# A change to a kernel

A Trainium2 kernel in raw Bass. Each change is traced through the code before it is run; then its result is given, and at the end why.

## The inputs

The reference program's inputs, by name, type and shape:

~~~text
x: float32 [2, 512, 512]
ctx_512: float32 [2, 1024, 128]
g_xattn: float32 [1]
g_ffn: float32 [1]
L0_xattn_Wq: float32 [2048, 512]
L0_xattn_w_kc_q: float32 [16, 128, 384]
L0_xattn_w_kc_kv: float32 [16, 128, 128]
L0_xattn_W_qr: float32 [16, 384, 64]
L0_xattn_W_kr: float32 [16, 128, 64]
L0_xattn_Wo: float32 [512, 2048]
L0_ffn_w1: float32 [2048, 512]
L0_ffn_g1: float32 [512]
L0_ffn_w2: float32 [2048, 512]
L0_ffn_g2: float32 [512]
L0_ffn_w3: float32 [512, 2048]
L0_ffn_g3: float32 [2048]
~~~

## The kernel

This version passes the check below. Parts that the changes do not touch are left out, as marked.

~~~python
from contextlib import ExitStack
import numpy as np
import concourse.bass as bass
from concourse import mybir
ALU = mybir.AluOpType
ACT = mybir.ActivationFunctionType
F32 = mybir.dt.float32
F32R = mybir.dt.float32r
BF16 = mybir.dt.bfloat16
FP8 = mybir.dt.float8e4
I32 = mybir.dt.int32
AX_X = mybir.AxisListType.X
P = 128
BATCH, SEQ, DIM = 2, 512, 512
LCTX, DC = 1024, 128
HEADS, HK, DCQ, R = 16, 128, 384, 64
FF = 2048
TOK = BATCH * SEQ
TT = TOK // P
ST = SEQ // P
LT = LCTX // P
DT = DIM // P
QT = DCQ // P
PAIRS = HEADS // 2
UNITS = 2 * HEADS
NF = 512
WPARTS = 4
WHALF = FF // 2
LN_EPS = 1e-05
RMS_EPS = 1e-08
QMAX = 127.0
MAGIC = 1.5 * 2.0 ** 23
ATANH_HALF = 0.5493061443340549
SCORE_STEP = {0: 0, 1: 1, 3: 2, 4: 3}
EXP_STEP = {s + 1: t for s, t in SCORE_STEP.items()}
INV_STEP = {s + 2: t for s, t in SCORE_STEP.items()}
# ... lines 37 to 47 stand in the diff
    def wanted(task):
        before = task[:2] == ("out", 1)
        behind = task[0] in ("m", "a") or task == ("q", 0) or task[0] == "k" and task[1] < 2
        return not (first and before or last and behind)
    return {c: task for c, task in SIDE[w].items() if wanted(task)}
PROLOGUE_TASKS = [("m",), ("a",), ("k", 0, 0), ("k", 0, 1), ("q", 0), ("k", 1, 0), ("k", 1, 1)]
def orders(first, last):
    seq = [t for w in range(4) for _, t in sorted(side_tasks(w, first, last).items())]
    skip = ST if first else 0
    return {t: i + skip for i, t in enumerate(seq)}
ORDER = {"first": orders(True, False), "mid": orders(False, False), "last": orders(False, True)}
SIDE_PER_PAIR = len(ORDER["mid"])
SIDE_BASE = len(PROLOGUE_TASKS) - ST
# ... lines 61 to 64 left out
def side_index(p, variant, task):
    return SIDE_PER_PAIR * p + (SIDE_BASE + ORDER[variant][task])
# ... lines 67 to 70 left out
def sides_until(p, variant, w, c):
# ... lines 72 to 75 left out
    count = sum(s <= c or v < w for v in range(w + 1) for s in side_tasks(v, variant == "first", variant == "last"))
# ... lines 77 to 81 left out
def build(nc, A):
    with ExitStack() as ctx:
        def sb(name, shape, dt=F32):
            return ctx.enter_context(nc.sbuf_tensor(name, shape, dt))
# ... lines 86 to 89 left out
        ident = sb("ident", [P, P])
        x_sb = sb("x_sb", [P, TT, DIM])
        small = sb("small", [P, 256])
        wq8 = sb("wq8", [P, 3 * WPARTS, FF], FP8)
        E = sb("E", [P, 2, ST, LCTX])
        w_sum = small[:, 0:24]
        w_tot = small[:, 24:48]
        w_mean = small[:, 48:51]
        w_thr = small[:, 51:54]
        w_nthr = small[:, 54:57]
        g_raw = small[:, 57:59]
        g_tanh = small[:, 59:61]
        negmax = small[:, 64:72]
        rowsum = small[:, 72:80]
        rowinv = small[:, 80:88]
        ln_mv = small[:, 96:112].rearrange("p (t c) -> p t c", c=2)
        ln_rstd = small[:, 112:120]
# ... lines 107 to 112 stand in the diff
        xnT = sa("xnT", [P, DT, TOK])
        kvT_hi = sa("kvT_hi", [P, BATCH, LCTX], F32R)
        kvT_lo = sa("kvT_lo", [P, BATCH, LCTX], F32R)
        kv_hi = sa("kv_hi", [P, BATCH, LT, DC], F32R)
        kv_lo = sa("kv_lo", [P, BATCH, LT, DC], F32R)
# ... lines 118 to 127 left out
        b_lo = sa("b_lo", [P, 2, DIM], F32R)
        wk_hi = sa("wk_hi", [P, 2, 2, R], F32R)
        wk_lo = sa("wk_lo", [P, 2, 2, R], F32R)
        wq_s = sa("wq_s", [P, 2, DIM])
        wkcq_s = sa("wkcq_s", [P, 2, QT, HK])
        wqr_s = sa("wqr_s", [P, 2, QT, R])
        wkv_s = sa("wkv_s", [P, 2, DC])
        wkr_s = sa("wkr_s", [P, 2, R])
        wo_s = sa("wo_s", [P, 2, DIM])
        w_stage = sa("w_stage", [P, 2, WHALF])
# ... lines 138 to 158 stand in the diff
        y_fac = fs[:, 32:36]
        y_deq = fs[:, 36:40]
        h_ms = fs[:, 40:42]
        h_rms = fs[:, 42:44]
        h_am4 = fs[:, 44:52]
        h_am = fs[:, 52:54]
# ... lines 165 to 178 stand in the diff
        ps_et, ps_side = ps_b[:, 0:2, :], ps_b[:, 2, :]
        ps_s4 = ps_s[:, :, :].rearrange("p a (b c) -> p (a b) c", c=NF)
        xn = E[:, 1, :, :].rearrange("p a b -> p (a b)").rearrange("p (t d) -> p t d", d=DIM)
        E0 = E[:, 0, :, :].rearrange("p a b -> p (a b)")
# ... lines 183 to 186 left out
        ld_qw, ld_kr, ld_bw, ld_g = (sem(n) for n in ("ld_qw", "ld_kr", "ld_bw", "ld_g"))
# ... lines 188 to 193 left out
        side_done, side_hi, side_freed = sem("side_done"), sem("side_hi"), sem("side_freed")
# ... lines 195 to 197 left out
        et_done, ethi_done, et_split, pv_done, ctxhi_done, ctx_done = (
            sem(n) for n in ("et_done", "ethi_done", "et_split", "pv_done", "ctxhi_done", "ctx_done"))
        pool_passed, pe_passed = sem("pool_passed"), sem("pe_passed")
        w_taken, w_total, thr_chain, w_neg_ready, w_tern_ready = (
            sem(n) for n in ("w_taken", "w_total", "thr_chain", "w_neg_ready", "w_tern_ready"))
# ... lines 203 to 207 left out
        LAST_SIDE = SIDE_PER_PAIR * 7 + SIDE_BASE + len(ORDER["last"])
# ... lines 209 to 219 left out
        y_ready, yg_ready, yam_ready, yms_ready, yms_scaled, yrms_ready, yfac_chain, q12_ready, ydeq_ready = (
            sem(n) for n in ("y_ready", "yg_ready", "yam_ready", "yms_ready", "yms_scaled", "yrms_ready",
                             "yfac_chain", "q12_ready", "ydeq_ready"))
        t12_done, q12T_ready, gate_done, up_done, sil_done, h_done, hg_done, ham_ready = (
            sem(n) for n in ("t12_done", "q12T_ready", "gate_done", "up_done", "sil_done", "h_done", "hg_done",
                             "ham_ready"))
        hms_ready, hms_scaled, hrms_ready, hfac_chain, hround_done, q3_ready, t3_done, et_free = (
            sem(n) for n in ("hms_ready", "hms_scaled", "hrms_ready", "hfac_chain", "hround_done", "q3_ready",
                             "t3_done", "et_free"))
        hdeq_ready = sem("hdeq_ready")
        mm3_done, side_read, stored, ffn_chain, atanh_dve, atanh_act, ln2_var, ln2_done, ln2_bias = (
            sem(n) for n in ("mm3_done", "side_read", "stored", "ffn_chain", "atanh_dve", "atanh_act", "ln2_var",
                             "ln2_done", "ln2_bias"))
        HC = FF // NF
        HCH = 4
# ... lines 235 to 242 stand in the diff
                for k in (0, 1):
                    step(2 * j + k, k, mm=True, norm=True, turn=True, quant=True, out=True)
            step(6, 0, mm=True, turn=True, quant=True, out=True)
# ... lines 246 to 280 stand in the diff
                        if c == 0 and not (isinstance(t, int) and t < 2):
                            pool.wait_ge(q3_ready, t - 1)
                        pool.wait_ge(h_done, 4 * t + (c + 1))
                        nc.gpsimd.tensor_tensor(hg[:, k, cols], h_f[:, k, cols], g3[:, cols], ALU.mult).then_inc(hg_done, 1)
# ... lines 285 to 294 stand in the diff
                    if mm:
                        cols = slice(c * NF, (c + 1) * NF)
                        pe.wait_ge(q12T_ready, t + 1)
                        if not (isinstance(t, int) and t == 0 and c < 2):
                            pe.wait_ge(h_done, 4 * t + (c - 1))
                        pe.sem_inc(pe_passed, 1)
                        for i, done in ((0, gate_done), (1, up_done)):
                            for d in range(DT):
# ... lines 303 to 312 stand in the diff
                        last.then_inc(t12_done, 1)
                    if out and c in T3_AT:
                        a = T3_AT.index(c)
                        if a == 0:
                            pe.wait_ge(q3_ready, t - 1)
                        pe.wait_ge(et_free, 2 * t + (a - 5 + ET_FREE0))
# ... lines 319 to 324 stand in the diff
                    pe.sem_inc(pe_passed, 1)
                    for f in range(FF // P):
                        last = nc.tensor.matmul(ps_side, q3T[:, k, f, :], wq8[:, 2 * DT + f // 4, (f % 4) * NF:(f % 4 + 1) * NF],
# ... lines 328 to 347 stand in the diff
                            act.wait_ge(ydeq_ready, t + 1)
                        act.wait_ge(gate_done, 4 * t + (c + 1))
# ... lines 350 to 363 stand in the diff
                        copy_act(q3T[:, k, 8 * a:8 * a + 8, :].rearrange("p c s -> p (c s)"), t3[:, a, :]).then_inc(et_free, 1)
                if quant:
                    act.wait_ge(hfac_chain, HCH * t)
                    nc.scalar.activation(hg[:, 1 - k, :], hg[:, 1 - k, :], ACT.Identity, bias=magic,
                                         scale=h_fac[:, 1 - k:2 - k]).then_inc(hround_done, 1)
                if mm:
# ... lines 370 to 412 stand in the diff
                    cols = slice(c * NF, (c + 1) * NF)
                    if c == 0 and not (isinstance(t, int) and t < 2):
                        dve.wait_ge(hms_ready, t - 1)
                        dve.wait_ge(hg_done, 4 * t - 4)
                    dve.wait_ge(up_done, 4 * t + (c + 1))
                    dve.wait_ge(sil_done, 4 * t + (c + 1))
                    nc.vector.scalar_tensor_tensor(h_f[:, k, cols], ps_s4[:, 2 + c % 2, :], y_deq[:, 2 * k + 1:2 * k + 2],
                                                   sil[:, c % 2, :], ALU.mult, ALU.mult).then_inc(h_done, 1)
                def chunk_max(c):
# ... lines 422 to 461 stand in the diff
                if quant:
                    dve.wait_ge(hrms_ready, t)
# ... lines 464 to 486 stand in the diff
                if mm:
                    chunk_max(3)
                if out:
                    dve.wait_ge(mm3_done, t - 1)
                    dve.wait_ge(hdeq_ready, t - 1)
                    x = x_tile(t - 2)
                    nc.vector.scalar_tensor_tensor(x, ps_side, h_deq[:, k:k + 1], x, ALU.mult, ALU.add).then_inc(side_read, 1)
            ffn_steps(step, dve.Fori)
        def load_qw(sp, p):
            sp.dma_start(wq_s[:, :, :], A["wq"][bass.ds(p, 1)].rearrange("o h k d -> k (o h) d")).then_inc(ld_qw, 16)
            sp.dma_start(wkcq_s[:, :, :, :], A["wkcqT"][bass.ds(p, 1)].rearrange("o q h t k -> q (o h) t k")).then_inc(ld_qw, 16)
            sp.dma_start(wqr_s[:, :, :, :], A["wqr"][bass.ds(p, 1)].rearrange("o q h t r -> q (o h) t r")).then_inc(ld_qw, 16)
        def load_kr(sp, p):
            sp.dma_start(wkr_s[:, :, :], A["wkr"][bass.ds(p, 1)].rearrange("o h d r -> d (o h) r")).then_inc(ld_kr, 16)
        def sp_pair(sp, p, variant, part):
            if variant != "last":
                sp.wait_ge(side_done, 2 if is0(p) else SIDE_PER_PAIR * p + (SIDE_BASE - SIDE_PER_PAIR + ORDER["mid"][("a",)] + 1))
                load_qw(sp, p + 1)
                sp.wait_ge(wk_ready, 2 * p + 2)
                load_kr(sp, p + 1)
            if not is0(p):
                sp.wait_ge(side_done, SIDE_PER_PAIR * p + (SIDE_BASE - SIDE_PER_PAIR + ORDER["mid"][("b", 1)] + 1))
            sp.dma_start(wkv_s[:, :, :], A["wkv"][bass.ds(p, 1)].rearrange("o h k d -> k (o h) d")).then_inc(ld_bw, 16)
            sp.dma_start(wo_s[:, :, :], A["woT"][bass.ds(p, 1)].rearrange("o h k d -> k (o h) d")).then_inc(ld_bw, 16)
            for g in range(6):
                if not (is0(p) and g < 2):
                    sp.wait_ge(w_taken, 6 * p + (g - 1))
# ... lines 514 to 538 left out
        def pool_pair(pool, p, last=False):
# ... lines 540 to 557 left out
        def side_matmuls(pe, p, variant, task, into, at=None):
# ... lines 559 to 575 left out
            elif kind == "k":
# ... lines 577 to 583 left out
                cols = slice(j * NF, (j + 1) * NF)
# ... lines 585 to 601 left out
            else:
                _, b, s = task
                pe.wait_ge(ctx_done, 4 * p + 2 if b == 0 else 4 * p)
                cols = slice(s * P, (s + 1) * P)
# ... lines 606 to 610 left out
        def score_matmuls(pe, p, w, t):
# ... lines 612 to 615 left out
            for j in range(2):
                cols = slice(j * NF, (j + 1) * NF)
# ... lines 618 to 659 left out
        def pe_last_out(pe, s):
            if s == 0:
                pe.wait_ge(et_split, LT * UNITS)
                pe.wait_ge(ctx_done, UNITS)
            if s == 3:
                pe.wait_ge(side_freed, LAST_SIDE + 1)
            into = ps_b[:, s % 3, :]
            cols = slice(s * P, (s + 1) * P)
            for h in range(2):
                nc.tensor.matmul(into, ctx_hi[:, h, cols], b_hi[:, h, :], start=(h == 0), stop=False)
                nc.tensor.matmul(into, ctx_lo[:, h, cols], b_hi[:, h, :], start=False, stop=False)
                last = nc.tensor.matmul(into, ctx_hi[:, h, cols], b_lo[:, h, :], start=False, stop=(h == 1))
            last.then_inc(side_done, 1)
        @block.tensor
        def _(pe):
# ... lines 675 to 678 left out
            for g in range(4):
                b, half = divmod(g, 2)
                if g in (1, 2):
                    pe.wait_ge(side_freed, g)
# ... lines 683 to 697 left out
            pe.wait_ge(side_freed, 5)
            for t in range(ST):
                score_matmuls(pe, 0, 0, t)
                if t < 2:
                    pe.wait_ge(side_freed, 3 + t)
                    side_matmuls(pe, 0, "first", PROLOGUE_TASKS[5 + t], ps_b[:, t, :], at=5 + t)
            pe_pair(pe, 0, "first")
            with pe.Fori(1, 4) as p:
                pe_pair(pe, p, "mid")
            with pe.Fori(4, 7) as p:
                pe_pair(pe, p, "mid")
# ... lines 709 to 716 stand in the diff
        def side_high(act, p, variant, task, bank_in, at=None):
            idx = side_index(p, variant, task) if at is None else at
            act.wait_ge(side_done, idx + 1)
            kind = task[0]
            if kind == "k":
                _, w, j = task
                last = copy_act(k_hi[:, w % 2, j * NF:(j + 1) * NF], bank_in)
            elif kind == "q":
                b = task[1]
                copy_act(q_st[0:R, b, 0, :], bank_in[0:R, :])
# ... lines 727 to 734 left out
        def exp_tile(act, p, w, t):
            act.wait_ge(max_done, 16 * p + (4 * w + t + 1))
            k = (w % 2) * ST + t
            nc.scalar.activation(E[:, w % 2, t, :], ps_s[:, t % 2, :], ACT.Exp, bias=negmax[:, k:k + 1],
                                 accum_out=rowsum[:, k:k + 1]).then_inc(exp_done, 1)
        def ctx_high(act, p, w):
            act.wait_ge(pv_done, 32 * p + (8 * w + 8))
            copy_act(ctx_hi[:, w % 2, :], ps_ctx[:, :]).then_inc(ctxhi_done, 1)
        def sum_half(act, p, g, part):
            j, half = divmod(g, 2)
            if not (is0(p) and g == 0):
                act.wait_ge(w_taken, 6 * p + g)
            act.wait_ge(ld_w[half], 48 * p + 16 * (j + 1))
            at = part * 2 + (8 * j + half)
            nc.scalar.activation(w_neg[:, :], w_stage[:, half, :], ACT.Abs, accum_out=w_sum[:, bass.ds(at, 1)])\
                .then_inc(w_taken, 1)
        def act_pair(act, p, variant, mode, part):
            g = 0
            for w in range(4):
                tasks = side_tasks(w, variant == "first", variant == "last")
                for c in range(LT):
# ... lines 756 to 759 left out
                    act.wait_ge(et_done, 32 * p + (8 * w + c + 1))
                    copy_act(et_hi[:, c % ET_RING, :], ps_b[:, bank(w, c, 0), :]).then_inc(ethi_done, 1)
                    late = c in tasks and tasks[c][0] == "q"
                    if c in tasks and tasks[c][0] in HI_KINDS and not late:
                        side_high(act, p, variant, tasks[c], ps_b[:, bank(w, c, 1), :])
                    if c in EXP_STEP and not (variant == "last" and w == 3):
                        exp_tile(act, *next_unit(p, w), EXP_STEP[c])
                    if late:
                        side_high(act, p, variant, tasks[c], ps_b[:, bank(w, c, 1), :])
                    if c == 5 and w in (1, 2) and variant != "last":
                        wk_high(act, w - 1, 16 * p + 32)
# ... lines 771 to 776 stand in the diff
            act.dma_start(trig, trig_dram).then_inc(ld_ctx, 16)
            act.wait_ge(ld_gate, 32)
            nc.scalar.activation(g_tanh, g_raw, ACT.Tanh).then_inc(gate_ready, 1)
# ... lines 780 to 782 left out
            copy_act(kv_hi[:, :, :, :], kv_raw).then_inc(kvhi_ready, 1)
            for g in range(4):
                b, half = divmod(g, 2)
                act.wait_ge(kvt_psum, g + 1)
                copy_act(kvT_hi[:, b, half * NF:(half + 1) * NF], ps_b[:, KVT_BANK[g], :]).then_inc(kvthi_ready, 1)
# ... lines 788 to 808 left out
        def side_low(dve, p, variant, task, bank_in, at=None, hi_at=None):
# ... lines 810 to 819 left out
            elif kind == "k":
                _, w, j = task
                cols = slice(j * NF, (j + 1) * NF)
# ... lines 823 to 833 left out
        def wk_low(dve, h, ready):
            dve.wait_ge(wkhi_ready, ready)
            nc.vector.tensor_tensor(wk_lo[:, h, :, :], wkr_s[:, h, :].rearrange("p (o r) -> p o r", o=1).broadcast_to([P, 2, R]),
                                    wk_hi[:, h, :, :].bitcast(F32), ALU.subtract).then_inc(wk_ready, 1)
        def max_tile(dve, p, w, t):
            dve.wait_ge(scores_done, 16 * p + (4 * w + t + 1))
            k = (w % 2) * ST + t
            nc.vector.tensor_reduce(negmax[:, k:k + 1], ps_s[:, t % 2, :], AX_X, ALU.max, negate=True).then_inc(max_done, 1)
        def inv_tile(dve, p, w, t):
            dve.wait_ge(exp_done, 16 * p + (4 * w + t + 1))
            k = (w % 2) * ST + t
            nc.vector.reciprocal(rowinv[:, k:k + 1], rowsum[:, k:k + 1]).then_inc(inv_done, 1)
        def ctx_low(dve, p, w):
            dve.wait_ge(ctxhi_done, 4 * p + (w + 1))
            lo_part(ctx_lo[:, w % 2, :], ps_ctx[:, :], ctx_hi[:, w % 2, :]).then_inc(ctx_done, 1)
        wq8_words = wq8[:, :, :].rearrange("p a b -> p (a b)").bitcast(I32)
        def quant_start(dve, p, g):
            j, half = divmod(g, 2)
            dve.wait_ge(w_taken, 6 * p + g)
# ... lines 853 to 855 left out
        def quant_end(dve, p, g, part):
            j, half = divmod(g, 2)
            nc.vector.scalar_tensor_tensor(w_tern[:, :], w_stage[:, half, :], w_thr[:, j:j + 1], w_neg[:, :],
                                           ALU.is_gt, ALU.subtract, saturate=False).then_inc(w_tern_ready, 1)
            dve.wait_ge(w_tern_ready, 6 * p + (g - 24 + 1))
            at = part * (FF // 4) + (j * WPARTS * FF // 4 + half * WHALF // 4)
            nc.vector.tensor_copy(wq8_words[:, bass.ds(at, WHALF // 4)], w_tern[:, :].bitcast(I32)).then_inc(w_taken, 1)
        def dve_pair(dve, p, variant, mode, part):
            g = 0
            for w in range(4):
# ... lines 866 to 872 stand in the diff
                    if c == CTX_STEP and w:
                        ctx_low(dve, p, w - 1)
                    elif c == CTX_STEP and variant != "first":
                        ctx_low(dve, p - 1, 3)
                    dve.wait_ge(ethi_done, 32 * p + (8 * w + c + 1))
                    lo_part(et_lo[:, c % ET_RING, :], ps_b[:, bank(w, c, 0), :], et_hi[:, c % ET_RING, :]).then_inc(et_split, 1)
# ... lines 879 to 881 left out
                    if c in tasks and not late:
                        side_low(dve, p, variant, tasks[c], ps_b[:, bank(w, c, 1), :])
                    if c in SCORE_STEP and scores:
                        max_tile(dve, *next_unit(p, w), SCORE_STEP[c])
                    if c == 5 and w in (1, 2) and variant != "last":
                        wk_low(dve, w - 1, 2 * p + (2 + w))
# ... lines 888 to 893 stand in the diff
        def _(dve):
            count = [0]
            def link(ins):
                count[0] += 1
                ins.then_inc(dve_pro, 1)
                dve.wait_ge(dve_pro, count[0])
            nc.vector.memset(mz[:, :, :], 0.0).then_inc(mz_zeroed, 1)
            nc.vector.memset(minus_half, -0.5)
            for t in range(TT):
# ... lines 903 to 920 left out
            nc.vector.tensor_tensor(kv_raw, kv_raw, rot, ALU.add).then_inc(kv_ready, 1)
# ... lines 922 to 925 left out
            for g in range(4):
                b, hf = divmod(g, 2)
                cols = slice(hf * NF, (hf + 1) * NF)
                dve.wait_ge(kvthi_ready, g + 1)
                lo_part(kvT_lo[:, b, cols], ps_b[:, KVT_BANK[g], :], kvT_hi[:, b, cols]).then_inc(kvt_ready, 1)
            dve.wait_ge(pow_done, 1)
            for t in range(TT):
                nc.vector.tensor_scalar(xn[:, t, :], x_sb[:, t, :], ln_mv[:, t, 0:1], ln_rstd[:, t:t + 1],
                                        ALU.subtract, ALU.mult).then_inc(xn_ready, 1)
# ... lines 935 to 948 left out
            nc.vector.tensor_reduce(w_mean, w_tot.rearrange("p (j c) -> p j c", j=3), AX_X, ALU.add).then_inc(thr_chain, 1)
            dve.wait_ge(thr_chain, 1)
            nc.vector.tensor_scalar(w_mean, w_mean, 1.0 / (DIM * FF), None, ALU.mult).then_inc(thr_chain, 1)
            dve.wait_ge(thr_chain, 2)
            nc.vector.tensor_scalar(w_thr, w_mean, RMS_EPS, ATANH_HALF, ALU.add, ALU.mult)
            nc.vector.tensor_scalar(w_nthr, w_mean, RMS_EPS, -ATANH_HALF, ALU.add, ALU.mult).then_inc(thr_chain, 1)
            dve.wait_ge(thr_chain, 3)
            with dve.Fori(4, 7) as p:
# ... lines 957 to 968 stand in the diff
    freqs = np.arange(LCTX, dtype=np.float32)[:, None] * inv_freq[None, :]
    cos = np.repeat(np.cos(freqs), 2, axis=-1)
    sin = np.repeat(np.sin(freqs), 2, axis=-1)
# ... lines 972 to 1001 left out
~~~

## The check

Each version is built for the chip and then run in the instruction-level simulator with its race detector on. The run must end, and the outputs must be finite and agree with the reference within bounds. A version can fail by a data race, a semaphore race, a deadlock, NaN or inf, wrong values, a read of memory that it has not written, or a refusal by the build. The simulator fills memory that was never written with NaN and refuses most reads of bytes that still belong to an earlier tile.

## Change 1, to the kernel above

~~~diff
--- before.py
+++ after.py
@@ -37,11 +37,12 @@
 PV_STEP = [[(1, 6)], [(1, 7)], [], [(0, 0), (0, 1)], [(0, 2)], [(0, 3)], [(0, 4)], [(0, 5)]]
 ET_RING = 4
 CTX_STEP = 2
-WEIGHT_STEPS = {0: (2, 6), 1: (4,), 2: (2, 6), 3: (6,)}
+WEIGHT_STEPS = {0: (2, 5), 1: (4,), 2: (2, 7), 3: (6,)}
+WEIGHT_STEPS_LAST = {0: (2, 5), 1: (4, 6), 2: (2,), 3: (0,)}
 SIDE = [
     {0: ("k", 2, 0), 1: ("k", 2, 1), 2: ("q", 1), 4: ("out", 1, 0), 5: ("out", 1, 1), 6: ("out", 1, 2), 7: ("out", 1, 3)},
     {1: ("m",), 2: ("k", 3, 0), 3: ("a",), 5: ("k", 3, 1), 6: ("b", 0), 7: ("b", 1)},
-    {0: ("k", 0, 0), 1: ("k", 0, 1), 2: ("q", 0), 4: ("out", 0, 0), 5: ("out", 0, 1), 6: ("out", 0, 2), 7: ("out", 0, 3)},
+    {0: ("k", 0, 0), 1: ("k", 0, 1), 2: ("q", 0), 3: ("out", 0, 0), 5: ("out", 0, 1), 6: ("out", 0, 2), 7: ("out", 0, 3)},
     {2: ("k", 1, 0), 5: ("k", 1, 1)},
 ]
 def side_tasks(w, first, last):
@@ -107,6 +108,13 @@
         ln_eps = small[:, 120:128]
         ln_st = small[:, 128:176].rearrange("p (t c) -> p t c", c=6)
         minus_half = small[:, 176:184]
+        f_atanh = small[:, 184:187]
+        f_w127 = small[:, 187:190]
+        f_scr = small[:, 190:208]
+        ln2_rstd = small[:, 208:216]
+        ln2_nbias = small[:, 216:224]
+        ln2_eps = small[:, 224:232]
+        ln2_mv = small[:, 232:248].rearrange("p (t c) -> p t c", c=2)
         att = ExitStack()
         def sa(name, shape, dt=F32):
             return att.enter_context(nc.sbuf_tensor(name, shape, dt))
@@ -138,21 +146,20 @@
         w_neg = sa("w_neg", [P, WHALF], BF16)
         w_tern = sa("w_tern", [P, WHALF], FP8)
         att.close()
+        fs = sb("fs", [P, 64])
+        identb = sb("identb", [P, P], BF16)
         qn12 = sb("qn12", [P, 2, 2, DIM], BF16)
         q12T = sb("q12T", [P, 2, 2, DT, P], BF16)
         y_f = sb("y_f", [P, 2, DIM])
         yg = sb("yg", [P, 2, 2, DIM])
-        junk = sb("junk", [P, FF + DIM])
+        g12 = sb("g12", [P, 2, DIM])
+        junk_y = sb("junk_y", [P, DIM])
+        junk_h = sb("junk_h", [P, FF])
         sil = sb("sil", [P, 2, NF])
         h_f = sb("h_f", [P, 2, FF])
         hg = sb("hg", [P, 2, FF])
         qn3 = sb("qn3", [P, 2, FF], BF16)
         q3T = sb("q3T", [P, 2, FF // P, P], BF16)
-        identb = sb("identb", [P, P], BF16)
-        fs = sb("fs", [P, 128])
-        f_atanh = fs[:, 0:3]
-        f_scr = fs[:, 3:21]
-        f_w127 = fs[:, 21:24]
         y_ms = fs[:, 24:26]
         y_rms = fs[:, 26:28]
         y_am = fs[:, 28:32]
@@ -165,14 +172,7 @@
         h_fac = fs[:, 54:56]
         h_deq = fs[:, 56:58]
         magic = fs[:, 58:59]
-        f_mhalf = fs[:, 59:61]
-        ln2_mv = fs[:, 64:80].rearrange("p (t c) -> p t c", c=2)
-        ln2_rstd = fs[:, 80:88]
-        ln2_nbias = fs[:, 88:96]
-        ln2_eps = fs[:, 96:104]
-        g_bc = E[:, 0, :, :].rearrange("p a b -> p (a b)")
-        g12 = g_bc[:, 0:2 * DIM].rearrange("p (k d) -> p k d", k=2)
-        g3 = g_bc[:, 2 * DIM:2 * DIM + FF]
+        g3 = E[:, 0, 0:2, :].rearrange("p a b -> p (a b)")
         ps_s = pst("ps_s", [P, 2, LCTX])
         ps_ctx = pst("ps_ctx", [P, NF])
         ps_b = pst("ps_b", [P, 3, NF])
@@ -235,8 +235,7 @@
         TURN_AT, T3_AT = 0, (1, 2)
         SIDE_READ0, ET_FREE0 = 1, 2
         def ffn_steps(step, loop):
-            step(-2, 0, norm=True)
-            step(-1, 1, norm=True, turn=True)
+            step(-1, 1, turn=True)
             step(0, 0, mm=True, norm=True, turn=True)
             step(1, 1, mm=True, norm=True, turn=True, quant=True)
             with loop(1, 3) as j:
@@ -246,35 +245,44 @@
             step(7, 1, mm=True, quant=True, out=True)
             step(8, 0, quant=True, out=True)
             step(9, 1, out=True)
+        LN2_GROUPS = (slice(0, 2), slice(2, ST), slice(ST, TT))
+        def t12_bank(t):
+            return (ps_s4[:, 3, :] if isinstance(t, int) and t < 0 else ps_ctx[:, :]).bitcast(BF16)
         def x_tile(t):
             return x_sb[:, bass.ds(t, 1), :].rearrange("p o d -> p (o d)")
         def ffn_sp(sp):
-            sp.wait_ge(et_done, LT * (UNITS - 1))
+            sp.wait_ge(et_done, LT * (UNITS - 2) + 1)
             sp.dma_start(g12[:, 0, :], A["g1"].partition_broadcast(P)).then_inc(ld_g, 16)
             sp.dma_start(g12[:, 1, :], A["g2"].partition_broadcast(P)).then_inc(ld_g, 16)
+            sp.wait_ge(et_done, LT * (UNITS - 1))
             sp.dma_start(g3, A["g3"].partition_broadcast(P)).then_inc(ld_g, 16)
             with sp.Fori(0, TT) as t:
                 sp.wait_ge(side_read, t + (SIDE_READ0 + 1))
                 sp.dma_start(out_dram[:, bass.ds(t, 1), :], x_sb[:, bass.ds(t, 1), :]).then_inc(stored, 16)
             sp.wait_ge(stored, 16 * TT)
         def ffn_pool(pool):
-            pool.wait_ge(ln2_var, 1)
-            nc.gpsimd.tensor_tensor(ln2_rstd, ln2_eps, minus_half, ALU.pow).then_inc(ln2_done, 1)
-            pool.wait_ge(ld_g, 48)
+            def ln2_root(i):
+                cols = LN2_GROUPS[i]
+                pool.wait_ge(ln2_var, i + 1)
+                nc.gpsimd.tensor_tensor(ln2_rstd[:, cols], ln2_eps[:, cols], minus_half[:, cols], ALU.pow).then_inc(ln2_done, 1)
             def inv_root(ms, scaled_sem, ready_sem, n, out, t):
                 pool.sem_inc(pool_passed, 1)
                 nc.gpsimd.tensor_scalar(ms, ms, 1.0 / n, RMS_EPS, ALU.mult, ALU.add).then_inc(scaled_sem, 1)
                 pool.wait_ge(scaled_sem, t + 1)
                 nc.gpsimd.tensor_tensor(out, ms, minus_half[:, 0:1], ALU.pow).then_inc(ready_sem, 1)
+            def normed(t, k):
+                if not (isinstance(t, int) and t < 0):
+                    pool.wait_ge(q12_ready, t + 1)
+                pool.wait_ge(y_ready, t + 3)
+                for i in range(2):
+                    nc.gpsimd.tensor_tensor(yg[:, k, i, :], y_f[:, k, :], g12[:, i, :], ALU.mult).then_inc(yg_ready, 1)
+                pool.wait_ge(yms_ready, t + 3)
+                inv_root(y_ms[:, k:k + 1], yms_scaled, yrms_ready, DIM, y_rms[:, k:k + 1], t + 2)
             def step(t, k, mm=False, norm=False, turn=False, quant=False, out=False):
                 if norm:
-                    if not (isinstance(t, int) and t < 0):
-                        pool.wait_ge(q12_ready, t + 1)
-                    pool.wait_ge(y_ready, t + 3)
-                    for i in range(2):
-                        nc.gpsimd.tensor_tensor(yg[:, k, i, :], y_f[:, k, :], g12[:, i, :], ALU.mult).then_inc(yg_ready, 1)
-                    pool.wait_ge(yms_ready, t + 3)
-                    inv_root(y_ms[:, k:k + 1], yms_scaled, yrms_ready, DIM, y_rms[:, k:k + 1], t + 2)
+                    normed(t, k)
+                if isinstance(t, int) and t == 0:
+                    ln2_root(2)
                 for c in range(HC if mm else 0):
                     if mm:
                         cols = slice(c * NF, (c + 1) * NF)
@@ -285,10 +293,14 @@
                 if mm:
                     pool.wait_ge(hms_ready, t + 1)
                     inv_root(h_ms[:, k:k + 1], hms_scaled, hrms_ready, FF, h_rms[:, k:k + 1], t)
+            ln2_root(0)
+            ln2_root(1)
+            pool.wait_ge(ld_g, 48)
+            normed(-2, 0)
+            normed(-1, 1)
             ffn_steps(step, pool.Fori)
         def ffn_pe(pe):
-            pe.wait_ge(w_taken, 48)
-            t12 = ps_ctx[:, :].bitcast(BF16).rearrange("p (i c s) -> p i c s", i=2, c=DT)
+            pe.wait_ge(w_taken, 46)
             t3 = ps_et.rearrange("p a b -> p (a b)").bitcast(BF16).rearrange("p (a c s) -> p a c s", a=2, c=8)
             def step(t, k, mm=False, norm=False, turn=False, quant=False, out=False):
                 for c in range(HC):
@@ -303,10 +315,14 @@
                                 last = nc.tensor.matmul(ps_s4[:, 2 * i + c % 2, :], q12T[:, k, i, d, :],
                                                         wq8[:, DT * i + d, cols], start=(d == 0), stop=(d == DT - 1))
                             last.then_inc(done, 1)
+                    if isinstance(t, int) and t == 0 and c == 0:
+                        for s in range(ST):
+                            pe_last_out(pe, s)
                     if turn and c == TURN_AT:
                         pe.wait_ge(q12_ready, t + 2)
                         if not (isinstance(t, int) and t < 0):
                             pe.wait_ge(q12T_ready, t + 1)
+                        t12 = t12_bank(t).rearrange("p (i c s) -> p i c s", i=2, c=DT)
                         for i in range(2):
                             for d in range(DT):
                                 last = nc.tensor.transpose(t12[:, i, d, :], qn12[:, 1 - k, i, d * P:(d + 1) * P], identb[:, :])
@@ -319,6 +335,8 @@
                         for b in range(8):
                             last = nc.tensor.transpose(t3[:, a, b, :], qn3[:, k, (8 * a + b) * P:(8 * a + b + 1) * P], identb[:, :])
                         last.then_inc(t3_done, 1)
+                if isinstance(t, int) and t == 1:
+                    pe.wait_ge(w_taken, 48)
                 if out:
                     pe.wait_ge(et_free, 2 * t + (ET_FREE0 - 2))
                     pe.wait_ge(side_read, t + (SIDE_READ0 - 2))
@@ -328,20 +346,40 @@
                                                 start=(f == 0), stop=(f == FF // P - 1))
                     last.then_inc(mm3_done, 1)
             ffn_steps(step, pe.Fori)
+        def atanh_act_part(act, i):
+            if i == 0:
+                act.wait_ge(atanh_dve, 4)
+                nc.scalar.activation(f_scr[:, 3:6], f_scr[:, 0:3], ACT.Ln).then_inc(atanh_act, 1)
+            else:
+                act.wait_ge(atanh_dve, 5)
+                nc.scalar.activation(f_scr[:, 6:9], f_atanh, ACT.Tanh).then_inc(atanh_act, 1)
+        def norm_act(act, t, k):
+            if isinstance(t, int) and t in (-2, 0, 1):
+                act.wait_ge(ln2_bias, {-2: 1, 0: 2, 1: 3}[t])
+            if not (isinstance(t, int) and t < 0):
+                act.wait_ge(yg_ready, 2 * t + 2)
+            nc.scalar.activation(y_f[:, k, :], x_tile(t + 2), ACT.Identity, bias=small[:, bass.ds(t + 218, 1)],
+                                 scale=small[:, bass.ds(t + 210, 1)]).then_inc(y_ready, 1)
+        def square_act(act, t, k):
+            if not (isinstance(t, int) and t < -1):
+                act.wait_ge(yms_ready, t + 2)
+            act.wait_ge(y_ready, t + 3)
+            nc.scalar.activation(junk_y[:, :], y_f[:, k, :], ACT.Square, accum_out=y_ms[:, k:k + 1]).then_inc(yms_ready, 1)
+        def ffn_act_early(act, w, c):
+            if w == 3:
+                if c == 1:
+                    norm_act(act, -2, 0)
+                    square_act(act, -2, 0)
+                elif c == 3:
+                    norm_act(act, -1, 1)
+                    square_act(act, -1, 1)
+                elif c in (4, 6):
+                    atanh_act_part(act, c // 2 - 2)
         def ffn_act(act):
-            act.wait_ge(atanh_dve, 4)
-            nc.scalar.activation(f_scr[:, 3:6], f_scr[:, 0:3], ACT.Ln).then_inc(atanh_act, 1)
-            act.wait_ge(atanh_dve, 5)
-            nc.scalar.activation(f_scr[:, 6:9], f_atanh, ACT.Tanh).then_inc(atanh_act, 1)
-            act.wait_ge(ln2_bias, 1)
-            t12 = ps_ctx[:, :].bitcast(BF16)
             t3 = ps_et.rearrange("p a b -> p (a b)").bitcast(BF16).rearrange("p (a c) -> p a c", a=2)
             def step(t, k, mm=False, norm=False, turn=False, quant=False, out=False):
                 if norm:
-                    if not (isinstance(t, int) and t < 0):
-                        act.wait_ge(yg_ready, 2 * t + 2)
-                    nc.scalar.activation(y_f[:, k, :], x_tile(t + 2), ACT.Identity, bias=fs[:, bass.ds(t + 90, 1)],
-                                         scale=fs[:, bass.ds(t + 82, 1)]).then_inc(y_ready, 1)
+                    norm_act(act, t, k)
                 for c in range(HC):
                     if mm:
                         if c == 0:
@@ -350,14 +388,10 @@
                         nc.scalar.activation(sil[:, c % 2, :], ps_s4[:, c % 2, :], ACT.Silu,
                                              scale=y_deq[:, 2 * k:2 * k + 1]).then_inc(sil_done, 1)
                     if norm and c == 0:
-                        if not (isinstance(t, int) and t < -1):
-                            act.wait_ge(yms_ready, t + 2)
-                        act.wait_ge(y_ready, t + 3)
-                        nc.scalar.activation(junk[:, FF:], y_f[:, k, :], ACT.Square,
-                                             accum_out=y_ms[:, k:k + 1]).then_inc(yms_ready, 1)
+                        square_act(act, t, k)
                     if turn and c == TURN_AT:
                         act.wait_ge(t12_done, t + 2)
-                        copy_act(q12T[:, 1 - k, :, :, :].rearrange("p i c s -> p (i c s)"), t12).then_inc(q12T_ready, 1)
+                        copy_act(q12T[:, 1 - k, :, :, :].rearrange("p i c s -> p (i c s)"), t12_bank(t)).then_inc(q12T_ready, 1)
                     if out and c in T3_AT:
                         a = T3_AT.index(c)
                         act.wait_ge(t3_done, 2 * t + (a - 3))
@@ -370,43 +404,118 @@
                     if not (isinstance(t, int) and t < 1):
                         act.wait_ge(hms_ready, t)
                     act.wait_ge(h_done, 4 * t + 4)
-                    nc.scalar.activation(junk[:, 0:FF], h_f[:, k, :], ACT.Square, accum_out=h_ms[:, k:k + 1]).then_inc(hms_ready, 1)
+                    nc.scalar.activation(junk_h[:, :], h_f[:, k, :], ACT.Square, accum_out=h_ms[:, k:k + 1]).then_inc(hms_ready, 1)
             ffn_steps(step, act.Fori)
+        chain_count = [0]
+        def link(dve, ins):
+            chain_count[0] += 1
+            ins.then_inc(ffn_chain, 1)
+            dve.wait_ge(ffn_chain, chain_count[0])
+        def ln2_stats(dve, i):
+            tiles = range(TT)[LN2_GROUPS[i]]
+            if i < 2:
+                dve.wait_ge(side_freed, side_index(7, "last", ("out", 0, tiles[-1])) + 1)
+            else:
+                dve.wait_ge(side_read, SIDE_READ0)
+            for t in tiles:
+                last = nc.vector.bn_stats(ln_st[:, t, :], x_sb[:, t, :])
+            link(dve, last)
+            for t in tiles:
+                last = nc.vector.bn_aggr(ln2_mv[:, t, :], ln_st[:, t, :])
+            link(dve, last)
+            cols = LN2_GROUPS[i]
+            nc.vector.tensor_scalar(ln2_eps[:, cols], ln2_mv[:, cols, 1], LN_EPS, None, ALU.add).then_inc(ln2_var, 1)
+        def ln2_negbias(dve, i):
+            cols = LN2_GROUPS[i]
+            dve.wait_ge(ln2_done, i + 1)
+            nc.vector.scalar_tensor_tensor(ln2_nbias[:, cols], ln2_mv[:, cols, 0], -1.0, ln2_rstd[:, cols], ALU.mult, ALU.mult)\
+                .then_inc(ln2_bias, 1)
+        def atanh_part(dve, i):
+            one_m, arg = f_scr[:, 9:12], f_scr[:, 0:3]
+            if i == 0:
+                nc.vector.tensor_scalar(one_m, w_mean, -1.0, 1.0, ALU.mult, ALU.add).then_inc(atanh_dve, 1)
+                dve.wait_ge(atanh_dve, 1)
+                nc.vector.reciprocal(f_scr[:, 12:15], one_m).then_inc(atanh_dve, 1)
+                dve.wait_ge(atanh_dve, 2)
+                nc.vector.tensor_scalar(f_scr[:, 15:18], w_mean, 1.0, None, ALU.add).then_inc(atanh_dve, 1)
+                dve.wait_ge(atanh_dve, 3)
+                nc.vector.tensor_tensor(arg, f_scr[:, 15:18], f_scr[:, 12:15], ALU.mult).then_inc(atanh_dve, 1)
+            elif i == 1:
+                dve.wait_ge(atanh_act, 1)
+                nc.vector.tensor_scalar(f_atanh, f_scr[:, 3:6], 0.5, None, ALU.mult).then_inc(atanh_dve, 1)
+                link(dve, nc.vector.tensor_tensor(f_scr[:, 15:18], f_scr[:, 15:18], one_m, ALU.mult))
+                link(dve, nc.vector.reciprocal(f_scr[:, 12:15], f_scr[:, 15:18]))
+            else:
+                dve.wait_ge(atanh_act, 2)
+                link(dve, nc.vector.tensor_tensor(f_scr[:, 6:9], w_mean, f_scr[:, 6:9], ALU.subtract))
+                link(dve, nc.vector.tensor_tensor(f_scr[:, 6:9], f_scr[:, 6:9], f_scr[:, 12:15], ALU.mult))
+                link(dve, nc.vector.tensor_tensor(f_atanh, f_atanh, f_scr[:, 6:9], ALU.add))
+                link(dve, nc.vector.tensor_scalar(f_atanh, f_atanh, 1.0 / QMAX, None, ALU.mult))
+                link(dve, nc.vector.tensor_scalar(f_w127, f_atanh, g_tanh[:, 1:2], None, ALU.mult))
+        def scales(dve, am, rms, fac, chain, at):
+            def chained(i, ins):
+                ins.then_inc(chain, 1)
+                dve.wait_ge(chain, at + (i + 1))
+            chained(0, nc.vector.tensor_scalar(am, am, rms, 1e-4, ALU.mult, ALU.max))
+            chained(1, nc.vector.reciprocal(fac, am))
+            ins = nc.vector.tensor_scalar(fac, fac, rms, QMAX, ALU.mult, ALU.mult)
+            chained(2, ins)
+        def norm_max(dve, t, k):
+            dve.wait_ge(yg_ready, 2 * t + 6)
+            nc.vector.tensor_reduce(y_am[:, 2 * k:2 * k + 2], yg[:, k, :, :], AX_X, ALU.max,
+                                    apply_absolute_value=True).then_inc(yam_ready, 1)
+        def norm_quant(dve, t, k):
+            dve.wait_ge(yrms_ready, t + 3)
+            dve.wait_ge(yam_ready, t + 3)
+            scales(dve, y_am[:, 2 * k:2 * k + 2], y_rms[:, k:k + 1], y_fac[:, 2 * k:2 * k + 2], yfac_chain, 4 * t + 8)
+            for i in range(2):
+                last = nc.vector.tensor_scalar(yg[:, k, i, :], yg[:, k, i, :], y_fac[:, 2 * k + i:2 * k + i + 1], MAGIC,
+                                               ALU.mult, ALU.add)
+            last.then_inc(yfac_chain, 1)
+            dve.wait_ge(yfac_chain, 4 * t + 12)
+            if not (isinstance(t, int) and t < 0):
+                dve.wait_ge(t12_done, t + 1)
+            nc.vector.tensor_scalar(qn12[:, k, :, :], yg[:, k, :, :], MAGIC, QMAX, ALU.subtract, ALU.min)\
+                .then_inc(q12_ready, 1)
+        def norm_deq(dve, t, k):
+            if not (isinstance(t, int) and t < 0):
+                dve.wait_ge(h_done, 4 * t + 4)
+            nc.vector.tensor_tensor(y_deq[:, 2 * k:2 * k + 2], y_am[:, 2 * k:2 * k + 2], f_atanh[:, 0:2], ALU.mult)\
+                .then_inc(ydeq_ready, 1)
+        def dve_last_outs(dve):
+            for s in range(ST):
+                dve.wait_ge(side_done, LAST_SIDE + s + 1)
+                x = x_sb[:, ST + s, :]
+                nc.vector.scalar_tensor_tensor(x, ps_b[:, s % 3, :], g_tanh[:, 0:1], x, ALU.mult, ALU.add)\
+                    .then_inc(side_freed if s < ST - 1 else side_read, 1)
+            dve.sem_inc(et_free, ET_FREE0)
+            ln2_stats(dve, 2)
+            ln2_negbias(dve, 2)
+        def ffn_dve_early(dve, w, c):
+            if w == 2 and c == 6:
+                ln2_stats(dve, 0)
+            elif w == 2 and c == 7:
+                ln2_negbias(dve, 0)
+                nc.vector.tensor_copy(identb[:, :], ident[:, :])
+                nc.vector.memset(magic, MAGIC)
+                atanh_part(dve, 0)
+            elif w == 3 and c == 0:
+                ln2_stats(dve, 1)
+            elif w == 3 and c == 1:
+                ln2_negbias(dve, 1)
+            elif w == 3 and c == 4:
+                norm_max(dve, -2, 0)
+                norm_quant(dve, -2, 0)
+            elif w == 3 and c == 5:
+                atanh_part(dve, 1)
+            elif w == 3 and c == 6:
+                norm_max(dve, -1, 1)
+                norm_quant(dve, -1, 1)
+            elif w == 3 and c == 7:
+                atanh_part(dve, 2)
+                norm_deq(dve, -2, 0)
+                norm_deq(dve, -1, 1)
         def ffn_dve(dve):
-            count = [0]
-            def link(ins):
-                count[0] += 1
-                ins.then_inc(ffn_chain, 1)
-                dve.wait_ge(ffn_chain, count[0])
-            one_m, arg = f_scr[:, 9:12], f_scr[:, 0:3]
-            nc.vector.tensor_copy(identb[:, :], ident[:, :])
-            nc.vector.memset(magic, MAGIC)
-            nc.vector.tensor_scalar(one_m, w_mean, -1.0, 1.0, ALU.mult, ALU.add).then_inc(atanh_dve, 1)
-            dve.wait_ge(atanh_dve, 1)
-            nc.vector.reciprocal(f_scr[:, 12:15], one_m).then_inc(atanh_dve, 1)
-            dve.wait_ge(atanh_dve, 2)
-            nc.vector.tensor_scalar(f_scr[:, 15:18], w_mean, 1.0, None, ALU.add).then_inc(atanh_dve, 1)
-            dve.wait_ge(atanh_dve, 3)
-            nc.vector.tensor_tensor(arg, f_scr[:, 15:18], f_scr[:, 12:15], ALU.mult).then_inc(atanh_dve, 1)
-            for t in range(TT):
-                last = nc.vector.bn_stats(ln_st[:, t, :], x_sb[:, t, :])
-            link(last)
-            for t in range(TT):
-                last = nc.vector.bn_aggr(ln2_mv[:, t, :], ln_st[:, t, :])
-            link(last)
-            nc.vector.tensor_scalar(ln2_eps, ln2_mv[:, :, 1], LN_EPS, None, ALU.add).then_inc(ln2_var, 1)
-            dve.wait_ge(atanh_act, 1)
-            nc.vector.tensor_scalar(f_atanh, f_scr[:, 3:6], 0.5, None, ALU.mult).then_inc(atanh_dve, 1)
-            link(nc.vector.tensor_tensor(f_scr[:, 15:18], f_scr[:, 15:18], one_m, ALU.mult))
-            link(nc.vector.reciprocal(f_scr[:, 12:15], f_scr[:, 15:18]))
-            dve.wait_ge(ln2_done, 1)
-            nc.vector.scalar_tensor_tensor(ln2_nbias, ln2_mv[:, :, 0], -1.0, ln2_rstd, ALU.mult, ALU.mult).then_inc(ln2_bias, 1)
-            dve.wait_ge(atanh_act, 2)
-            link(nc.vector.tensor_tensor(f_scr[:, 6:9], w_mean, f_scr[:, 6:9], ALU.subtract))
-            link(nc.vector.tensor_tensor(f_scr[:, 6:9], f_scr[:, 6:9], f_scr[:, 12:15], ALU.mult))
-            link(nc.vector.tensor_tensor(f_atanh, f_atanh, f_scr[:, 6:9], ALU.add))
-            link(nc.vector.tensor_scalar(f_atanh, f_atanh, 1.0 / QMAX, None, ALU.mult))
-            link(nc.vector.tensor_scalar(f_w127, f_atanh, g_tanh[:, 1:2], None, ALU.mult))
             def step(t, k, mm=False, norm=False, turn=False, quant=False, out=False):
                 n = 1 - k
                 def product(c):
@@ -422,40 +531,12 @@
                     dve.wait_ge(hg_done, 4 * t + (c + 1))
                     nc.vector.tensor_reduce(h_am4[:, 4 * k + c:4 * k + c + 1], hg[:, k, c * NF:(c + 1) * NF], AX_X,
                                             ALU.max, apply_absolute_value=True).then_inc(ham_ready, 1)
-                def scales(am, rms, fac, chain, at):
-                    def chained(i, ins):
-                        ins.then_inc(chain, 1)
-                        dve.wait_ge(chain, at + (i + 1))
-                    chained(0, nc.vector.tensor_scalar(am, am, rms, 1e-4, ALU.mult, ALU.max))
-                    chained(1, nc.vector.reciprocal(fac, am))
-                    ins = nc.vector.tensor_scalar(fac, fac, rms, QMAX, ALU.mult, ALU.mult)
-                    chained(2, ins)
-                def norm_max():
-                    dve.wait_ge(yg_ready, 2 * t + 6)
-                    nc.vector.tensor_reduce(y_am[:, 2 * k:2 * k + 2], yg[:, k, :, :], AX_X, ALU.max,
-                                            apply_absolute_value=True).then_inc(yam_ready, 1)
-                def norm_quant():
-                    dve.wait_ge(yrms_ready, t + 3)
-                    dve.wait_ge(yam_ready, t + 3)
-                    scales(y_am[:, 2 * k:2 * k + 2], y_rms[:, k:k + 1], y_fac[:, 2 * k:2 * k + 2], yfac_chain, 4 * t + 8)
-                    for i in range(2):
-                        last = nc.vector.tensor_scalar(yg[:, k, i, :], yg[:, k, i, :], y_fac[:, 2 * k + i:2 * k + i + 1], MAGIC,
-                                                       ALU.mult, ALU.add)
-                    last.then_inc(yfac_chain, 1)
-                    dve.wait_ge(yfac_chain, 4 * t + 12)
-                    if not (isinstance(t, int) and t < 0):
-                        dve.wait_ge(t12_done, t + 1)
-                    nc.vector.tensor_scalar(qn12[:, k, :, :], yg[:, k, :, :], MAGIC, QMAX, ALU.subtract, ALU.min)\
-                        .then_inc(q12_ready, 1)
-                def norm_deq():
-                    if mm:
-                        dve.wait_ge(h_done, 4 * t + 4)
-                    nc.vector.tensor_tensor(y_deq[:, 2 * k:2 * k + 2], y_am[:, 2 * k:2 * k + 2], f_atanh[:, 0:2], ALU.mult)\
-                        .then_inc(ydeq_ready, 1)
                 if mm:
                     if not (isinstance(t, int) and t < 0):
                         dve.wait_ge(ydeq_ready, t + 1)
                     product(0)
+                    if isinstance(t, int) and t == 0:
+                        dve_last_outs(dve)
                 if mm:
                     product(1)
                     chunk_max(0)
@@ -464,23 +545,23 @@
                     dve.wait_ge(ham_ready, 4 * t)
                     nc.vector.tensor_reduce(h_am[:, n:n + 1], h_am4[:, 4 * n:4 * n + 4], AX_X, ALU.max).then_inc(hfac_chain, 1)
                     dve.wait_ge(hfac_chain, HCH * t - (HCH - 1))
-                    scales(h_am[:, n:n + 1], h_rms[:, n:n + 1], h_fac[:, n:n + 1], hfac_chain, HCH * t - (HCH - 1))
+                    scales(dve, h_am[:, n:n + 1], h_rms[:, n:n + 1], h_fac[:, n:n + 1], hfac_chain, HCH * t - (HCH - 1))
                     if not (isinstance(t, int) and t < 2):
                         dve.wait_ge(side_read, t + (SIDE_READ0 - 2))
                     nc.vector.tensor_tensor(h_deq[:, n:n + 1], h_am[:, n:n + 1], f_w127[:, 2:3], ALU.mult).then_inc(hdeq_ready, 1)
                 if norm:
-                    norm_max()
+                    norm_max(dve, t, k)
                 if mm:
                     product(2)
                     chunk_max(1)
                 if mm:
                     product(3)
                 if norm:
-                    norm_quant()
+                    norm_quant(dve, t, k)
                 if mm:
                     chunk_max(2)
                 if norm:
-                    norm_deq()
+                    norm_deq(dve, t, k)
                 if quant:
                     dve.wait_ge(hround_done, t)
                     nc.vector.tensor_scalar(qn3[:, n, :], hg[:, n, :], MAGIC, QMAX, ALU.subtract, ALU.min).then_inc(q3_ready, 1)
@@ -709,8 +790,6 @@
             pe_pair(pe, 7, "last")
             for back, tile in PV_STEP[0] + PV_STEP[1]:
                 pv_matmuls(pe, 7, 3, tile)
-            for s in range(ST):
-                pe_last_out(pe, s)
             ffn_pe(pe)
         def copy_act(out, in_):
             return nc.scalar.activation(out, in_, ACT.Copy)
@@ -771,6 +850,8 @@
                     if c in WEIGHT_STEPS.get(w, ()) and mode == "sum":
                         sum_half(act, p, g, part)
                         g += 1
+                    if variant == "last":
+                        ffn_act_early(act, w, c)
         @block.scalar
         def _(act):
             act.dma_start(kv_raw, ctx_dram).then_inc(ld_ctx, 16)
@@ -866,7 +947,7 @@
                 tasks = side_tasks(w, variant == "first", variant == "last")
                 scores = not (variant == "last" and w == 3)
                 for c in range(LT):
-                    quant = c in WEIGHT_STEPS.get(w, ()) and mode == "quant"
+                    quant = c in (WEIGHT_STEPS_LAST if variant == "last" else WEIGHT_STEPS).get(w, ()) and mode == "quant"
                     if quant:
                         quant_start(dve, p, g)
                         dve.wait_ge(w_neg_ready, 6 * p + (g - 24 + 1))
@@ -888,6 +969,8 @@
                     if quant:
                         quant_end(dve, p, g, part)
                         g += 1
+                    if variant == "last":
+                        ffn_dve_early(dve, w, c)
                     if late:
                         side_low(dve, p, variant, tasks[c], ps_b[:, bank(w, c, 1), :])
         @block.vector
@@ -957,12 +1040,6 @@
                 dve_pair(dve, p, "mid", "quant", p - 4)
             dve_pair(dve, 7, "last", "quant", 3)
             ctx_low(dve, 7, 3)
-            for s in range(ST):
-                dve.wait_ge(side_done, LAST_SIDE + s + 1)
-                x = x_sb[:, ST + s, :]
-                nc.vector.scalar_tensor_tensor(x, ps_b[:, s % 3, :], g_tanh[:, 0:1], x, ALU.mult, ALU.add)\
-                    .then_inc(side_freed if s < ST - 1 else side_read, 1)
-            dve.sem_inc(et_free, ET_FREE0)
             ffn_dve(dve)
 def trig_tables():
     inv_freq = (np.float32(1.0) / np.float32(10000.0) ** (np.arange(0, DC, 2, dtype=np.float32) / np.float32(DC))).astype(np.float32)
~~~

### Trace

1. The hunks, in order.
- `WEIGHT_STEPS` moves; `WEIGHT_STEPS_LAST` is new; `("out", 0, 0)` moves from step 4 to step 3 of w=2.
- `small` gains columns 184 to 248 (atanh scratch, second layer-norm statistics).
- `fs`, `identb`, `qn12`, `q12T`, `y_f`, `yg`, `g12`, `junk_y` now head the region reused after `att.close()`; `g3` becomes `E[:, 0, 0:2, :]`.
- `step(-2)` is dropped and `step(-1)` keeps only the turn; `t12_bank` puts that turn in `ps_s4` bank 3.
- SP loads `g12` at `et_done` 241 and `g3` at 248.
- Pool takes three `ln2_root` groups and runs `normed(-2)`, `normed(-1)` before the steps.
- PE starts at `w_taken` 46, runs `pe_last_out` inside step 0, and waits for 48 at t=1.
- ACT and DVE run early FFN parts inside pair 7; `dve_last_outs` follows `product(0)` of t=0.

2. Counts of weight steps. The new table gives 2+1+2+1 = 6 and the last table 2+2+1+1 = 6, so g runs 0..5 as before. After 24 sum and 18 quant increments, pair 7 brings `w_taken` to 46 after g=3. g//2 is 0 or 1 up to there, so all gate and up weights are in `wq8`. Down weights (j=2) are read only by `out`, first at t=2; PE waits for 48 at the integer t=1.

3. Overlay in bytes per partition, taking the reused region to start at `xnT`. Old: `xnT` 0-16384, `kvT_hi` to 24576, `kvT_lo` to 32768, `kv_hi` to 40960, `kv_lo` to 49152. New: `fs` 0-256, `identb` to 512, `qn12` to 4608, `q12T` to 8704, `y_f` to 12800, `yg` to 20992, `g12` to 25088, `junk_y` to 27136, `junk_h` to 35328, `sil` to 39424, `h_f` to 55808, `hg` to 72192. Early writes therefore land in `xnT` and `kvT`.

4. Does the `g12` load hit live `kvT`? It covers 20992-25088, batch 1 of `kvT_hi` included. The "k" tasks write `k_hi[:, w % 2, j * NF:...]` over LCTX, two halves, so they turn `kvT` into keys and scores use those keys. The last k task of pair 7 is ("k", 3, 1) at w=1, step 5. `LT * (UNITS - 2) + 1` = 241 is the first transposed tile of w=2. The Trainium skill's page on TensorE says matmuls complete in program order, which puts the k reads before it. The bodies of the k and score matmuls are left out; the shapes support this reading.

5. `xnT` overlay. In the last variant m, a and ("q", 0) are filtered out, and ("q", 1) sits at w=0, step 2. The first write there is `identb` on DVE at w=2, step 7. `yg` (partly batch 0 of `kvT_hi`) is written by Pool after `ld_g` 48, hence after `et_done` 248. `junk_y` is written at w=3, step 1. These come after the reads.

6. `g3` is in `E[:, 0]`, whose last owner is unit 30. Its transposes are all done at 248, and no scores follow unit 31, which uses `E[:, 1]`.

7. Statistics. `ln2_stats(0)` at w=2, c=6 needs out tiles 0 and 1, which are at steps 3 and 5; group 1 at w=3, c=0 needs steps 6 and 7. Each waits on `side_freed` at the exact index. `ln2_negbias(0)` at w=2, c=7 waits for `ln2_done` 1: Pool reaches it after its last pair. The last inverse is at step 6 of w=2, so that work can finish without DVE step 7. The body of `pool_pair` is left out.

8. Does `WEIGHT_STEPS_LAST` run ahead of a helper engine? The producer of `w_neg_ready` is in the left-out lines of `quant_start`. No printed line makes another engine supply it at the old steps.

9. Early waits in w=3. ACT c=1 needs `ln2_bias` 1 from DVE w=2, c=7. Pool `normed(-2)` needs `y_ready` 1, `yms_ready` 1 and `ld_g` 48. DVE c=4 needs `yg_ready` 2 and `yrms_ready` 1. ACT c=4 needs `atanh_dve` 4 (given at w=2, c=7); DVE c=5 needs `atanh_act` 1; ACT c=6 needs `atanh_dve` 5; DVE c=7 needs `atanh_act` 2. Every edge points to an earlier step, so there is no cycle.

10. Chains. `yfac_chain` starts at 4t+8: 0 for t=-2 and 4 for t=-1, ending at 4 and 8. `chain_count` follows the traced order of the single DVE stream. `norm_deq(-2)` and `norm_deq(-1)` come after the linked `f_atanh` and give `ydeq_ready` 2.

11. Steps -1 and 0. PE waits `q12_ready` 1 and transposes into `ps_s4` bank 3; ACT copies it and raises `q12T_ready` to 1. Step 0, c=0 waits for that and writes banks 0 and 2. Up of c=1 writes bank 3, already copied. Then `pe_last_out` waits `et_split` 256 and `ctx_done` 32, after which the turn may use `ps_ctx`: its last reader is `ctx_low(dve, 7, 3)`.

12. Could step 0 lock? `pe_last_out` s=3 needs one `side_freed` from `dve_last_outs`, which follows `product(0)`, which needs sil(0). ACT runs sil(0) and `square_act(0)` before blocking on `t12_done` 2. DVE then needs `ln2_done` 3, and Pool reaches `ln2_root(2)` after `normed(0)`, which needs `y_ready` 3 and `yms_ready` 3, both issued by then. PE then turns on `q12_ready` 2, already given. It all drains.

13. Does FFN data land on `ctx_hi` or `b_hi` before the late outputs? In that window only `sil[:, 0]` and `h_f` 39424-41472 are new beyond `junk_y`, both on `kv_hi`/`kv_lo`, whose PV reads precede the gate matmul on PE. Pool writes `hg` only after `ln2_root(2)`, hence after `ln2_var` 3, hence after the late outputs. That settles the unseen address of `ctx_hi`.

14. Layer-norm indices. Tile t+2 reads scale at 208+t+2 and bias at 216+t+2, which match `t + 210` and `t + 218`. Waits are 1, 2, 3 at t=-2, 0, 1; tile 3 at t=1 needs only 2 and tile 4 at t=2 is covered. `f_mhalf` is dropped, and the powers take `minus_half`, set in the prologue.

15. Moving out(0,0) to step 3: it waits `ctx_done` 4p+2, raised by `ctx_low` of unit 1 at DVE step 2 of w=2. Task b1 finished at w=1, step 7, before it on DVE. The bank function is left out; `sides_until` counts from `side_tasks`, so its counts follow the move.

16. Space: the overlay up to `q3T` is 88576 bytes, plus about 75 KB of permanent buffers named, well under the limit.

17. Weighing: no fault stands. The riskiest access is the `g12` load over `kvT`, closed by `sp.wait_ge(et_done, LT * (UNITS - 2) + 1)`. What remains is the unseen bank and Pool lines. The forecast is a pass.

Verdict before the run: it passes the check (chance of passing: 77 in 100).

### Result

The version passed the check.

## Why change 1 passed

A near version failed with a data race:

~~~text
RaceCondition: Single-core race (core 0)
READ(x_sb) without proper synchronization with prior op WRITE(x_sb) which is DVE instruction #853, but this READ is only synchronized with DVE instructions through #851.
[cut]
~~~

From that version to this one:

~~~diff
--- before.py
+++ after.py
@@ -414,4 +414,8 @@
         def ln2_stats(dve, i):
             tiles = range(TT)[LN2_GROUPS[i]]
+            if i < 2:
+                dve.wait_ge(side_freed, side_index(7, "last", ("out", 0, tiles[-1])) + 1)
+            else:
+                dve.wait_ge(side_read, SIDE_READ0)
             for t in tiles:
                 last = nc.vector.bn_stats(ln_st[:, t, :], x_sb[:, t, :])
~~~

`ln2_stats` reads `x_sb` on DVE when DVE's own read-modify-write instructions on `x_sb` were issued only shortly before it. The code's rule is that such a pair needs a completed semaphore. The Trainium skill's VectorE page agrees: the DRAIN does not make a same-engine read-after-write safe. For groups 0 and 1 the line `dve.wait_ge(side_freed, side_index(7, "last", ("out", 0, tiles[-1])) + 1)` waits for the last output tile of the group. For group 2 `dve.wait_ge(side_read, SIDE_READ0)` waits for tile 7's write, the one that increments `side_read`, and ScalarE/VectorE queues are strict FIFO.

The near version lacks exactly these waits. Its message names a READ of `x_sb` against the DVE WRITE #853, with order known only through #851. The reader is likely `bn_stats` on DVE, since the added lines stand directly before it. Which group met the race is not printed. That #851 was covered likely comes from earlier cross-engine waits that already imply its completion.

In the passing kernel before the change, all `bn_stats` of the second layer norm ran in `ffn_dve` after the last outputs, with several `atanh_dve` waits between. Moving them beside the output tasks and `dve_last_outs` makes a wait or an explicit drain necessary for groups 0 and 2.

On a chip. No chip run of this version is shown, and a pass in the simulator leaves that open.

The trace in hindsight. The forecast was right. Step 7 decided the near fault: it cites the `side_freed` waits for tiles 0 and 1 and for tiles 2 and 3. It treats them as a matter of index and does not state the same-engine hazard. The `side_read` wait of group 2 is not named; step 12 covers only the lock. The closing step ranks the `g12` load as riskiest, while the near run shows the `x_sb` reads breaking.

The recounts hold, among them 46, 241, 248, 88576 and `yfac_chain` 4 and 8.

The run settles for the checker the doubts on `pool_pair` (step 7), `w_neg_ready` (step 8), the k and score matmuls (step 4) and the bank function (step 15), all resting on left-out lines.

To carry over. When VectorE statistics are moved next to VectorE instructions that update the same tile, check in each group for a VectorE wait on the increment of the last update or of a later VectorE instruction, or for an explicit drain, including the group that signals through a different semaphore.
